# A change to a kernel

A Trainium2 kernel in raw Bass. Each change is traced through the code before it is run; then its result is given, and at the end why.

## The inputs

The reference program's inputs, by name, type and shape:

~~~text
x: float32 [3125, 64]
src: int32 [100000]
dst: int32 [100000]
edge_attr_64: float32 [100000, 64]
L0_gnn_Wq: float32 [64, 256]
L0_gnn_Wk: float32 [64, 256]
L0_gnn_Wv: float32 [64, 256]
L0_gnn_Wo: float32 [256, 64]
L0_gnn_gamma: float32 [64]
L0_gnn_beta: float32 [64]
L1_gnn_W0: float32 [3, 64, 64]
L1_gnn_b0: float32 [64]
L1_gnn_W1: float32 [3, 64, 64]
L1_gnn_b1: float32 [64]
L2_gnn_W1: float32 [64, 128]
L2_gnn_b1: float32 [128]
L2_gnn_ln_g: float32 [128]
L2_gnn_ln_b: float32 [128]
L2_gnn_W2: float32 [128, 64]
L2_gnn_b2: float32 [64]
L2_gnn_eps: float32 [1]
L3_gnn_fc_w: float32 [64, 64]
L3_gnn_attn_w: float32 [1, 128]
~~~

## The kernel

This version passes the check below. Parts that the changes do not touch are left out, as marked.

~~~python
from contextlib import ExitStack
import numpy as np
import concourse.bass as bass
import concourse.mybir as mybir
F32 = mybir.dt.float32
BF16 = mybir.dt.bfloat16
I32 = mybir.dt.int32
I16 = mybir.dt.int16
ALU = mybir.AluOpType
ACT = mybir.ActivationFunctionType
AX = mybir.AxisListType
P = 128
N = 3125
D = 64
E = 100000
H = 4
NB = -(-N // P)
NP = NB * P
LAST = N - (NB - 1) * P
TP = 125
T = 8
GE = TP * T
G = E // GE
W = 40
SUB = 16
# ... lines 26 to 32 left out
HK = KEYS // 2
# ... lines 34 to 41 left out
C2 = 40
# ... lines 43 to 47 left out
ROW = D + 2
# ... lines 49 to 58 left out
class Own:
    def __init__(self, eng, sem, base=0):
        self.eng, self.sem, self.base, self.n = eng, sem, base, 0
    def did(self, ins):
        ins.then_inc(self.sem, 1)
        self.n += 1
        return self.n
    def settle(self, step=None):
        self.eng.wait_ge(self.sem, self.base + (step or self.n))
    def step(self, ins):
        self.did(ins)
        self.settle()
def over(ap, shape):
    return ap.unsqueeze(2).to_broadcast(shape)
# ... lines 73 to 86 left out
def root(nc, st, b):
    return nc.scalar.activation(st[:, 3, 0:b], st[:, 2, 0:b], ACT.Sqrt)
def prepare(nc, I, S, sb, sem):
    B = S.A
    at = [0]
    def carve(cols, dt=F32):
# ... lines 93 to 95 left out
    X = carve(NB * D).rearrange("p (b f) -> p b f", b=NB)
    Hn = carve(NB * D).rearrange("p (b f) -> p b f", b=NB)
    tmp = carve(NB * D).rearrange("p (b f) -> p b f", b=NB)
# ... lines 99 to 101 left out
    rows = "p (c e) -> p c e"
# ... lines 103 to 110 left out
    HT = carve(NP)
# ... lines 112 to 119 left out
    with nc.Block() as block:
        @block.sync
        def _(sp):
# ... lines 123 to 142 left out
        def _(g):
            own = Own(g, q["ownp"])
            own.did(g.memset(S.ident[:, :], 0.0))
            g.iota(ramp, pattern=[[1, KEYS]], base=0, channel_multiplier=0).then_inc(q["const"], 1)
            g.iota(S.third[:, :], pattern=[[0, 1]], base=0, channel_multiplier=171).then_inc(q["const"], 1)
            for t in range(T):
                op = g.memset(offI[:, t:t + 1], OFF[t])
            op.then_inc(q["const"], 1)
            own.settle()
            g.affine_select(out=S.ident[:, :], in_=S.ident[:, :], compare_op=ALU.not_equal, fill=1.0, base=0,
                            pattern=[[-1, P]], channel_multiplier=1).then_inc(q["const"], 1)
        @block.vector
        def _(v):
# ... lines 156 to 176 left out
                v.sem_inc(q["var"], 1)
# ... lines 178 to 190 left out
        def _(act):
# ... lines 192 to 217 left out
        def _(pe):
# ... lines 219 to 253 left out
def order(nc, I, S, sb, sem):
    B = S.A
    at = [0]
    def carve(cols, dt=F32):
# ... lines 258 to 260 left out
    K = C2 * TC
    src, dst, hiI, pos, cbI = (carve(K, I32)[0:TP, :] for _ in range(5))
    hi = carve(K + TC)[0:TP, :]
    rank, main, over_, xa, xb, t1 = (carve(K)[0:TP, :] for _ in range(6))
# ... lines 265 to 284 left out
    offs, count1, c1 = carve(T), carve(4), carve(4)
# ... lines 286 to 301 left out
    with nc.Block() as block:
        @block.sync
        def _(sp):
            sp.dma_start(src.rearrange("p (c t) -> p c t", t=TC), I["src"].rearrange("(c p t) -> p c t", p=TP, t=TC)).then_inc(q["src"], 16)
            sp.dma_start(dst.rearrange("p (c t) -> p c t", t=TC), I["dst"].rearrange("(c p t) -> p c t", p=TP, t=TC)).then_inc(q["dst"], 16)
            sp.dma_start(dg[0:C2, :], I["dst"].rearrange("(g e) -> g e", g=C2)).then_inc(q["dgrp"], 16)
            sp.dma_start(dg1[0:G, :], I["dst"].rearrange("(g e) -> g e", g=G)).then_inc(q["dgrp1"], 16)
            sp.wait_ge(q["zero"], 1)
            sp.dma_start(S.zrow.unsqueeze(0), zrow[0:1, :]).then_inc(q["zrow"], 16)
            sp.wait_ge(q["d16"], 1)
            sp.dma_start(S.dst16.rearrange("(g e) -> g e", g=G), dg16[0:G, :]).then_inc(q["stored"], 16)
            sp.wait_ge(q["items1"], 1)
            sp.dma_start(S.items.rearrange("(p c) k -> p (c k)", p=P), item1.rearrange("p c k -> p (c k)")).then_inc(q["stored"], 16)
            sp.wait_ge(q["pairs"], 1)
            sp.dma_start(S.pairs.rearrange("(c p t) k -> p c (t k)", p=TP, t=TC),
                         pairs.rearrange("p (c t) k -> p c (t k)", t=TC)).then_inc(q["stored"], 16)
            sp.wait_ge(q["items"], 1)
            sp.dma_start(S.items2.rearrange("(p c) k -> p (c k)", p=P), item.rearrange("p c k -> p (c k)")).then_inc(q["stored"], 16)
            sp.wait_ge(q["pos"], 1)
            sp.dma_start(S.pos, pos).then_inc(q["stored"], 16)
            sp.wait_ge(q["stored"], 80)
        @block.scalar
        def _(act):
            act.wait_ge(q["zrow"], 16)
            n = OVB * ROW // ZL
            act.dma_start(S.sorted[0:OVB, :].rearrange("(n r) c -> n (r c)", n=n),
                          S.zrow.unsqueeze(0).to_broadcast([n, ZL])).then_inc(S.cleared, 16)
        @block.gpsimd
        def _(g):
# ... lines 331 to 363 left out
        def _(v):
# ... lines 365 to 447 left out
            v.sem_inc(q["rows"], 1)
# ... lines 449 to 491 left out
        def _(pe):
# ... lines 493 to 523 left out
def attend(nc, I, S, sb, sem):
    HT = T // 2
# ... lines 526 to 532 left out
    prod = sb("prod", [P, HT * H * D], F32)
    at = sb("at", [P, T, SUB], BF16)
# ... lines 535 to 545 left out
    key, top = (small[0:TP, k, 0:T] for k in range(2))
# ... lines 547 to 556 left out
    with nc.Block() as block:
        @block.sync
        def _(sp):
# ... lines 560 to 582 left out
        def _(g):
# ... lines 584 to 607 left out
        def _(v):
# ... lines 609 to 632 left out
            with v.Fori(0, pairs_of(v)) as j:
                for s in range(2):
# ... lines 635 to 644 left out
                    def products(hf):
                        v.wait_ge(q["scores"], 2 * i + hf + 1)
                        v.wait_ge(q["summed"], 2 * i + hf + 2)
                        for t in range(HT):
                            v.wait_ge(got[s][HT * hf + t], j * 16 + 16)
                        v.tensor_tensor(prod[0:TP, :].rearrange("p (t h f) -> p t h f", t=HT, h=H),
                                        S.ps[0:TP, hf * 1024:(hf + 1) * 1024].rearrange("p (t h f) -> p t h f", t=HT, h=H),
                                        hsrc[0:TP, s, HT * hf:HT * (hf + 1), :].unsqueeze(2).to_broadcast(four),
                                        ALU.mult).then_inc(q["scores_free"], 1)
# ... lines 654 to 657 left out
                    def add_counts(k):
                        part = S.Apad[:, 0:NB * NP].rearrange("p (b n) -> p b n", b=NB)[:, :, bass.ds(b + k * (W // 2), W // 2)]
                        seen = S.ps[:, 2048 + 512 * k:2048 + 512 * k + HK].rearrange("p (w b) -> p b w", b=NB)
# ... lines 661 to 705 left out
        def _(act):
# ... lines 707 to 714 left out
            def rows(n, s, seen):
# ... lines 716 to 741 left out
        def _(pe):
# ... lines 743 to 749 left out
            def weigh(n, s):
                pe.wait_ge(q["u_free"], n + 1)
                pe.wait_ge(q["ao"], n + 1)
                sums = S.ps[0:D, 3072:3072 + H * W]
                pe.matmul(sums, blank[:, 0:D], blank[:, 0:H * W], start=True, stop=False, skip_group_check=True)
                for t in range(T):
                    mm = pe.matmul(sums.rearrange("d (h w) -> d h w", h=H)[:, :, OFF[t]:OFF[t] + SUB], hsrc[0:TP, s, t, :],
                                   AO[0:TP, t, :, :], start=False, stop=(t == T - 1), skip_group_check=True)
                mm.then_inc(q["ao_free"], 1)
                pe.wait_ge(q["ao_free"], n + 2)
                pe.sem_inc(q["u"], 1)
# ... lines 761 to 769 left out
            with pe.Fori(0, n) as j:
                for s in range(2):
# ... lines 772 to 789 left out
                    for t in range(T):
                        pe.wait_ge(q["hot"], T * i + t + 1)
                        k0, k1 = OFF[t] * NB, OFF[t] * NB + SK
                        for k in range(2):
                            c0, c1 = max(k0, k * HK), min(k1, (k + 1) * HK)
# ... lines 795 to 811 left out
def linear_pe(nc, S, q, srcs, XT, weights, width):
    pe = nc.tensor
    K = srcs[0].shape[2]
# ... lines 815 to 838 left out
def spread(nc, I, S, sb, sem):
    f3 = [P, NB, D]
    flat = "p b f -> p (b f)"
    work = sb("w_work", [P, 6144], F32)
    view = lambda a, b: work[:, a:b]
    T0, T1, X = (view(k * NB * D, (k + 1) * NB * D).rearrange("p (b f) -> p b f", f=D) for k in range(3))
# ... lines 845 to 853 left out
    bias = sb("c_b", [P, 2, D], F32)
    zeros = sb("c_zeros", [P, SP3 * D], BF16)
    UN = 5
# ... lines 857 to 860 left out
    GN = 5
    WIDE = GN * P
    es = view(0, 2 * NB * ROW).rearrange("p (s b c) -> p s b c", s=2, b=NB)
# ... lines 864 to 884 left out
    mp = S.R[:, 1500:1500 + GN * SP3 * D].bitcast(BF16).rearrange("p (s b d f) -> p s b d f", s=2, b=GN, d=SP3)
    pidx = S.R[:, 1460:1462]
# ... lines 887 to 893 stand in the diff
    qr = {n: sem("r_" + n) for n in ("load0", "load1", "sc0", "sc1", "packed", "tail", "ready", "carrier", "acarrier")}
    qm = {n: sem("m_" + n) for n in (
# ... lines 896 to 902 stand in the diff
        return S.A[:, r * NP + c * P:r * NP + (c + 1) * P]
    def pairs_of(eng):
# ... lines 905 to 907 left out
    with nc.Block() as block:
        @block.sync
        def _(sp):
            sp.dma_start(T0, S.h0.rearrange("(b p) f -> p b f", p=P)).then_inc(q["h"], 16)
            sp.wait_ge(q["pads"], 1)
            sp.dma_start(X[:, 0:NB - 1, :], I["x"][0:(NB - 1) * P, :].rearrange("(b p) f -> p b f", p=P)).then_inc(q["x"], 16)
# ... lines 914 to 916 left out
            for k, (w, b) in enumerate(((I["L1_gnn_W0"], I["L1_gnn_b0"]), (I["L1_gnn_W1"], I["L1_gnn_b1"]))):
                sp.dma_start(Wc[:, k, :, :], w.rearrange("k i o -> i k o")).then_inc(qc["w"], 16)
                sp.dma_start(bias[:, k, :], b.unsqueeze(0).to_broadcast([P, D])).then_inc(qc["w"], 16)
            sp.wait_ge(S.cleared, 16)
            r = sp.value_load(S.ovn[0:1, 2:3], min_val=0, max_val=E)
            sp.dma_start(S.sorted[bass.ds(r + OVB, P), :], S.zrow[0:ROW].unsqueeze(0).to_broadcast([P, ROW])).then_inc(qr["tail"], 16)
            def half(c, hf):
                sp.dma_start(load[0:TP, hf, :, 0:D],
                             I["edge_attr_64"][bass.ds(c * CE, CE), :].rearrange("(p t) f -> p t f", t=TC)[:, hf * HALF:(hf + 1) * HALF, :]
                             ).then_inc(qr[f"load{hf}"], 16)
                sp.dma_start(pr[0:TP, hf, :, :],
                             S.pairs[bass.ds(c * CE, CE), :].rearrange("(p t) k -> p t k", t=TC)[:, hf * HALF:(hf + 1) * HALF, :]
                             ).then_inc(qr[f"load{hf}"], 16)
# ... lines 930 to 943 stand in the diff
            g.iota(rampI, pattern=[[1, P]], base=1, channel_multiplier=0).then_inc(qm["consti"], 1)
            g.iota(hiI, pattern=[[P, NB]], base=0, channel_multiplier=0).then_inc(qm["consti"], 1)
            g.iota(pidxI, pattern=[[0, 1]], base=0, channel_multiplier=1).then_inc(qm["consti"], 1)
            g.wait_ge(qr["tail"], 16)
            with g.Fori(0, C2) as c:
# ... lines 949 to 958 left out
            with g.Fori(0, rest_of(g)) as k:
                g.wait_ge(qm["oidx"], k + 1)
                g.sem_inc(qr["carrier"], 1)
                g.indirect_dma_start(out=ohg, out_offset=None, in_=S.h2[:, :],
                                     in_offset=bass.IndirectOffsetOnAxis(ap=oidx[:, 0:1], axis=0)).then_inc(qm["ohg"], 16)
        @block.tensor
        def _(pe):
            for b in range(NB):
                if b % 8 == 0 and b >= 16:
                    pe.wait_ge(q["hpt_free"], b // 8 - 1)
                mm = pe.transpose(S.ps[:, 3072 + 512 * (b // 8 % 2) + D * (b % 8):3072 + 512 * (b // 8 % 2) + D * (b % 8) + D],
# ... lines 970 to 976 stand in the diff
                for m in range(c):
                    pe.matmul(S.bank[n % 3 * 2][:, m * P:(m + 1) * P], block_at(i, j + m), S.identb[:, :], start=True, stop=True)
# ... lines 979 to 981 left out
            pe.wait_ge(q["back_v"], len(groups))
            pe.wait_ge(q["back_a"], len(groups))
# ... lines 984 to 1017 left out
            pe.sem_inc(qm["sc"], 2)
# ... lines 1019 to 1035 left out
            with pe.Fori(0, pairs_of(pe)) as jj:
                for s in range(2):
# ... lines 1038 to 1057 left out
                    def scatter(n):
# ... lines 1059 to 1065 left out
                        mm.then_inc(qm["sc"], 1)
# ... lines 1067 to 1070 left out
            with pe.Fori(0, rest_of(pe)) as k:
                pe.wait_ge(qm["omsg"], k + 1)
                for b in range(NB):
                    pe.wait_ge(qm["ob"], k * NB + b + 1)
# ... lines 1075 to 1080 stand in the diff
            act.wait_ge(q["var"], 1)
            root(nc, st, NB).then_inc(q["root"], 1)
            act.wait_ge(q["store"], 1)
            act.dma_start(S.xs.rearrange("(p b) f -> p b f", p=P), X).then_inc(q["stored"], 16)
            act.wait_ge(q["var2"], 1)
            root(nc, st, NB).then_inc(q["root2"], 1)
            for n in range(7):
                w = min(512, NP - 512 * n)
                act.wait_ge(q["row"], n + 1)
                act.copy(S.hpT[0:1, 512 * n:512 * n + w], S.bank[n % 6][0:1, 0:w]).then_inc(q["rowc"], 1)
            act.wait_ge(q["rdeg"], 1)
# ... lines 1092 to 1111 left out
            def bring(i, s, g, b):
                act.dma_start(spot[:, s, :], S.items2[bass.ds(i, 1), :].to_broadcast([P, 2])).then_inc(qm[f"spot{s}"], 16)
                act.dma_start(hw[:, s, :, :], S.h3[bass.ds(b, P)]).then_inc(qm[f"hw{s}"], 16)
                act.wait_ge(qr["ready"], g * 2 + 2)
                act.dma_start(es[:, s, :, :], S.sorted[bass.ds(g * SLOTS, SLOTS), :].rearrange("(p b) c -> p b c", p=P)).then_inc(qm[f"es{s}"], 16)
# ... lines 1117 to 1145 left out
        def _(v):
# ... lines 1147 to 1171 left out
            norm_steps(nc, own, T0, T0, T1, st, D, False, turn_of(q, "var", "root"))
            v.wait_ge(q["gam"], 32)
            v.wait_ge(q["x"], 32)
            row = lambda k: gam[:, k, :].unsqueeze(1).to_broadcast(f3)
# ... lines 1176 to 1178 left out
            v.sem_inc(q["store"], 1)
            norm_steps(nc, own, X, T0, T1, st, D, True, turn_of(q, "var2", "root2"))
            tb = T1.rearrange(flat).bitcast(BF16).rearrange("p (b n) -> p b n", n=P)
            wide = [P, NB - 1, P]
# ... lines 1183 to 1190 left out
            v.sem_inc(q["rdeg"], 1)
# ... lines 1192 to 1199 left out
            for c in range(2):
                for k, (src, out) in enumerate(((T0, T1), (T1, T2))):
# ... lines 1202 to 1205 left out
                    v.sem_inc(qc["ready"], 1)
                    sf = src.rearrange(flat)
                    of = out.rearrange(flat)
                    with v.Fori(0, NB // UN) as i:
                        mine = Own(v, p["own"], i * (UN * 3))
                        for m in range(UN):
                            b = i * UN + m
                            cols = bass.ds(i * (UN * D) + m * D, D)
# ... lines 1214 to 1230 left out
                    v.sem_inc(lins[c]["lin_used"], 1)
# ... lines 1232 to 1235 left out
            norm_steps(nc, own, T1, T0, T2, st, D, True, turn_of(qc, "var", "root"))
# ... lines 1237 to 1266 left out
            with v.Fori(0, pairs_of(v)) as jj:
                for s in range(2):
                    i = jj * 2 + s
                    for n in range(GN):
                        k = (5 * s + n) % 2
                        cols = slice(n * GN, (n + 1) * GN)
# ... lines 1273 to 1283 left out
                        v.tensor_tensor(mp[:, k, :, 2, :], msg[:, k, :, :], mp[:, k, :, 1, :], ALU.subtract).then_inc(qm["low"], 1)
# ... lines 1285 to 1287 left out
            v.sem_inc(qm["ob_free"], GN)
            REST = 9
            with v.Fori(0, rest_of(v)) as k:
# ... lines 1291 to 1303 left out
                for b in range(NB):
                    v.wait_ge(qm["ob_free"], k * NB + b + 1)
                    op = v.tensor_scalar(olo[:, b % GN, :], ramp1, own_hi[:, b:b + 1], None, ALU.is_equal).then_inc(qm["ob"], 1)
                v.wait_ge(qm["ob_free"], k * NB + NB + GN)
                v.sem_inc(qm["o_free"], 1)
                mine.step(v.tensor_copy(of[:, 1:2], of[:, 0:1]))
# ... lines 1310 to 1316 stand in the diff
    W1 = sb("l_w1", [D, 2 * D], F32)
    W2 = sb("l_w2", [2 * D, D], F32)
    rows = sb("l_rows", [P, 3, 2 * D], F32)
    b2 = sb("l_b2", [P, D], F32)
    eps = sb("l_eps", [P, 1], F32)
# ... lines 1322 to 1336 stand in the diff
            sp.dma_start(X, S.x2.rearrange(flat, p=P)).then_inc(q["x"], 16)
            sp.dma_start(W1[:, :], I["L2_gnn_W1"]).then_inc(q["w"], 16)
            sp.dma_start(W2[:, :], I["L2_gnn_W2"]).then_inc(q["w"], 16)
            for k, r in enumerate((I["L2_gnn_b1"], I["L2_gnn_ln_g"], I["L2_gnn_ln_b"])):
                sp.dma_start(rows[:, k, :], r.unsqueeze(0).to_broadcast([P, 2 * D])).then_inc(q["w"], 16)
            sp.dma_start(b2[:, :], I["L2_gnn_b2"].unsqueeze(0).to_broadcast([P, D])).then_inc(q["w"], 16)
# ... lines 1343 to 1354 stand in the diff
            pe.transpose(S.bank[0][0:D, 0:D], fc[:, :], S.ident[0:D, 0:D])
            pe.matmul(S.bank[1][0:D, 0:2], fc[:, :], att[:, :], start=True, stop=True).then_inc(q["fct"], 1)
            pe.wait_ge(q["in1"], 1)
            pe.wait_ge(q["w"], 96)
            linear_pe(nc, S, lins[0], [Hm], XT, [W1[:, :]], 2 * D)
            pe.wait_ge(q["in2"], 1)
            linear_pe(nc, S, lins[1], [Y], XT, [W2[:, :]], D)
# ... lines 1362 to 1369 stand in the diff
            act.copy(Wz[:, 0:D], S.bank[0][0:D, 0:D]).then_inc(q["wz"], 1)
            act.copy(Wz[:, D:D + 2], S.bank[1][0:D, 0:2]).then_inc(q["wz"], 1)
            linear_act(nc, S, lins[0], 1, D, XT)
            act.wait_ge(q["var"], 1)
            root(nc, st, NB).then_inc(q["root"], 1)
            linear_act(nc, S, lins[1], 1, 2 * D, XT)
# ... lines 1376 to 1383 stand in the diff
            v.wait_ge(q["h"], 32)
            own.step(v.scalar_tensor_tensor(Y[:, :, 0:D], Hm, eps[:, :], acc, ALU.mult, ALU.add))
            own.step(v.tensor_tensor(Hm, Hm, Y[:, :, 0:D], ALU.add))
            v.sem_inc(q["in1"], 1)
            v.wait_ge(q["w"], 96)
            for b in range(NB):
                v.wait_ge(lins[0]["lin"], b + 1)
                v.tensor_tensor(Y[:, b, :], S.bank[4 + b % 2][:, 0:2 * D], rows[:, 0, :], ALU.add).then_inc(lins[0]["lin_used"], 1)
            v.wait_ge(lins[0]["lin_used"], NB)
            def turn_of(var, done):
                def f():
                    v.sem_inc(q[var], 1)
                    v.wait_ge(q[done], 1)
                return f
            norm_steps(nc, own, Y, Y, tmp, st, 2 * D, False, turn_of("var", "root"))
            row = lambda k: rows[:, k, :].unsqueeze(1).to_broadcast([P, NB, 2 * D])
            own.step(v.tensor_tensor(tmp, tmp, row(1), ALU.mult))
            own.step(v.tensor_tensor(tmp, tmp, row(2), ALU.add))
            own.step(v.tensor_scalar(Y, tmp, 0.0, None, ALU.max))
            v.sem_inc(q["in2"], 1)
            v.wait_ge(q["x"], 16)
            own.step(v.tensor_tensor(X, X, b2[:, :].unsqueeze(1).to_broadcast(f3), ALU.add))
            for b in range(NB):
# ... lines 1407 to 1612 stand in the diff
            return lambda name, shape, dt: stack.enter_context(nc.sbuf_tensor(name, shape, dt))
        taken = []
        def sem(name):
            taken.append(nc.alloc_semaphore(name))
            return taken[-1]
        def dram(name, shape, dt=F32):
            return nc.dram_tensor(name, shape, dt, kind="Internal").ap()
        keep = sb_in(ctx)
        S = Shared()
        S.Apad = keep("A", [P, PAD + NB * NP], BF16)
        S.A = S.Apad[:, PAD:PAD + NB * NP]
        S.ident = keep("ident", [P, P], F32)
        S.identb = keep("identb", [P, P], BF16)
# ... lines 1626 to 1632 stand in the diff
        S.bank = [S.ps[:, 512 * k:512 * (k + 1)] for k in range(8)]
        S.items = dram("items", [P * IC, 2], I32)
        S.h0, S.xs, S.hs, S.x2, S.h2 = (dram(n, [NP, D]) for n in ("h0", "x1", "h1", "x2", "h2"))
        S.edges = dram("edge_table", [G, TP, 5, T])
        S.dst16 = dram("dst_rows", [E], I16)
        S.r3 = dram("r3", [NPW, SP3, H * D], BF16)
        S.h3 = dram("h3", [NP3, SP3, D], BF16)
        S.items2 = dram("items2", [P * IC2, 2], I32)
        S.pairs = dram("edge_pairs", [E, 2])
# ... lines 1642 to 1652 stand in the diff
                more = sb_in(layer0)
                S.Mo = more("Mo", [D, H * D], F32)
                S.ramp = more("ramp", [P, KEYS], I16)
                prepare(nc, I, S, None, sem)
                order(nc, I, S, None, sem)
                S.before = list(taken)
                taken.clear()
                with ExitStack() as scratch:
                    attend(nc, I, S, sb_in(scratch), sem)
# ... lines 1662 to 1671 stand in the diff
def kernel(**inputs):
    import numpy as _np
# ... lines 1674 to 1686 left out
~~~

## The check

Each version is built for the chip and then run in the instruction-level simulator with its race detector on. The run must end, and the outputs must be finite and agree with the reference within bounds. A version can fail by a data race, a semaphore race, a deadlock, NaN or inf, wrong values, a read of memory that it has not written, or a refusal by the build. The simulator fills memory that was never written with NaN and refuses most reads of bytes that still belong to an earlier tile. The race detector takes semaphore waits and drains, with what follows from them, as order. Queue order serves between TensorE's matmuls and transposes, except in the row-tile case below; on another engine it does not order a compute instruction's write after an earlier compute instruction's read, whatever the distance. It also counts as data races, when nothing orders them, two engines on one PSUM bank and 32-partition quadrant, reads included; two matmuls from different row tiles of one tiling mode into one bank and quadrant; and two Pool instructions in which different Q7 cores both read or both write the same 16 partitions, the cores being counted from each operand's start partition. A wait on an engine's compute instruction covers its earlier compute instructions. Most reads of SBUF or PSUM bytes last written under another tensor's name are refused, padding included.

## Change 1, to the kernel above

~~~diff
--- before.py
+++ after.py
@@ -887,7 +887,7 @@
     pidxI = view(5975, 5976).bitcast(I32)
     q = {n: sem("t_" + n) for n in (
         "x", "h", "gam", "own", "pair", "back_v", "back_a", "hpt", "hpt_free", "one", "var", "root", "turned",
-        "rdeg", "rootd", "store", "stored", "var2", "root2", "pads", "all", "row", "rowc")}
+        "rdeg", "rootd", "again", "store", "stored", "var2", "root2", "pads", "all", "row", "rowc")}
     qc = {n: sem("c_" + n) for n in ("w", "ready", "var", "root", "x", "xdone", "hdone", "stored", "blk", "zeros", "own")}
     props = [{n: sem(f"c_{n}{k}") for n in ("prod", "free", "own")} for k in range(4)]
     lins = [{n: sem(f"c_{n}{k}") for n in LINEAR} for k in range(2)]
@@ -896,7 +896,11 @@
         "es0", "es1", "hw0", "hw1", "spot0", "spot1", "const", "consti", "own", "own2", "dl", "bc", "oht", "hg", "x", "hi", "rem", "mid", "low", "lo",
         "sc", "cleared", "oes", "oidx", "ohg", "ob", "ob_free", "omsg", "o_free")}
     spans = [S.bank[k][:, 0:WIDE // 2].bitcast(BF16) for k in range(2)]
-    groups = [(i, j, min(4, NB - j)) for i in range(NB) for j in range(i + 1, NB, 4)]
+    groups = [(i, j, min(4, i - j)) for i in range(1, NB) for j in range(0, i, 4)]
+    kept = [sem(f"t_kept{k}") for k in range(5)]
+    KR = 5 * NP
+    AFTER = 23
+    TAKE = 2
     ACC = 2048
     acc = S.ps[:, ACC:ACC + NB * D].rearrange("p (b f) -> p b f", f=D)
     def block_at(r, c):
@@ -930,14 +934,26 @@
                 sp.dma_start(to[0:TP, hf, :], S.pos[:, bass.ds(c * TC + hf * HALF, HALF)]).then_inc(qr[f"load{hf}"], 16)
             for hf in range(2):
                 half(0, hf)
-            with sp.Fori(0, C2 - 1) as c:
+            def both(c):
                 for hf in range(2):
                     sp.wait_ge(qr[f"sc{hf}"], c * (16 * HALF) + 16 * HALF)
                     sp.sem_inc(qr["ready"], 1)
                     half(c + 1, hf)
+            def again(r):
+                sp.dma_start(S.A[:, bass.ds(r * NP, TAKE * NP)], S.counts[:, bass.ds(r * NP, TAKE * NP)]).then_inc(q["again"], 16)
+            with sp.Fori(0, AFTER) as c:
+                both(c)
+            sp.wait_ge(props[3]["prod"], NB)
+            with sp.Fori(0, NB // TAKE) as c:
+                both(c + AFTER)
+                again(c * TAKE)
+            with sp.Fori(AFTER + NB // TAKE, C2 - 1) as c:
+                both(c)
+            sp.dma_start(S.A[:, (NB - 1) * NP:NB * NP], S.counts[:, (NB - 1) * NP:NB * NP]).then_inc(q["again"], 16)
             for hf in range(2):
                 sp.wait_ge(qr[f"sc{hf}"], C2 * 16 * HALF)
                 sp.sem_inc(qr["ready"], 1)
+            sp.wait_ge(q["again"], 16 * (NB // TAKE + 1))
         @block.gpsimd
         def _(g):
             nc.clear_and_free_semaphores(S.done)
@@ -970,7 +986,10 @@
                                   S.hpT[:, b * P:(b + 1) * P], S.ident[0:D, 0:D])
                 if b % 8 == 7 or b == NB - 1:
                     mm.then_inc(q["hpt"], 1)
+            pe.wait_ge(kept[0], 16)
             for n, (i, j, c) in enumerate(groups):
+                if j == 0 and i % 5 == 0:
+                    pe.wait_ge(kept[i // 5], 16)
                 if n >= 3:
                     pe.wait_ge(q["back_v"], n - 2)
                     pe.wait_ge(q["back_a"], n - 2)
@@ -1075,6 +1094,8 @@
                     pe.matmul(acc[:, b, :], olo[:, b % GN, :], omsg, start=False, stop=False, skip_group_check=True).then_inc(qm["ob_free"], 1)
         @block.scalar
         def _(act):
+            for k in range(5):
+                act.dma_start(S.counts[:, k * KR:(k + 1) * KR], S.A[:, k * KR:(k + 1) * KR]).then_inc(kept[k], 16)
             for n, (i, j, c) in enumerate(groups):
                 act.wait_ge(q["pair"], n + 1)
                 act.copy(S.A[:, i * NP + j * P:i * NP + (j + c) * P], S.bank[n % 3 * 2 + 1][:, 0:c * P]).then_inc(q["back_a"], 1)
@@ -1310,7 +1331,7 @@
                 assert mine.n == REST
 def mlp(nc, I, S, sb, sem):
     f3 = [P, NB, D]
-    X, Hm = (sb(n, f3, F32)[:, :, :] for n in ("l_x", "l_h"))
+    X, Z, Hm = S.X[:, :, :], S.Z, sb("l_h", f3, F32)[:, :, :]
     Y, tmp = (sb(n, [P, NB, 2 * D], F32)[:, :, :] for n in ("l_y", "l_tmp"))
     st = sb("l_st", [P, 4, NB], F32)[:, :, :]
     XT = sb("l_XT", [P, 2, P], F32)
@@ -1322,15 +1343,12 @@
     fc = sb("l_fc", [D, D], F32)
     att = sb("l_att", [D, 2], F32)
     Wz = sb("l_wz", [D, D + 2], F32)
-    esT = sb("l_esT", [NB, P], F32)
     acc = S.ps[:, 2048:2048 + NB * D].rearrange("p (b f) -> p b f", f=D)
-    q = {n: sem("l_" + n) for n in ("x", "h", "w", "w3", "own", "var", "root", "in1", "in2", "in3", "store", "stored",
-                                    "fct", "wz", "var2", "root2", "es", "est", "estc")}
+    q = {n: sem("l_" + n) for n in ("x", "h", "w", "w3", "own", "var", "root", "in1", "in2", "in3", "fct", "wz", "var2", "root2")}
     lins = [{n: sem(f"l_{n}{k}") for n in LINEAR} for k in range(3)]
     with nc.Block() as block:
         @block.sync
         def _(sp):
-            by = "(b p) f -> p b f"
             flat = "(p b) f -> p b f"
             sp.dma_start(Hm, S.h2.rearrange(flat, p=P)).then_inc(q["h"], 16)
             sp.dma_start(eps[:, :], I["L2_gnn_eps"].unsqueeze(0).to_broadcast([P, 1])).then_inc(q["h"], 16)
@@ -1343,12 +1361,6 @@
             sp.dma_start(fc[:, :], I["L3_gnn_fc_w"]).then_inc(q["w3"], 16)
             with nc.allow_non_contiguous_dma(reason="128 values, once"):
                 sp.dma_start(att[:, :], I["L3_gnn_attn_w"].rearrange("o (k c) -> c (o k)", k=2)).then_inc(q["w3"], 16)
-            sp.wait_ge(q["store"], 1)
-            sp.dma_start(S.x3.rearrange(by, p=P), X).then_inc(q["stored"], 16)
-            sp.wait_ge(q["estc"], 1)
-            sp.dma_start(S.z.rearrange(flat, p=P), Y[:, :, 0:D + 2]).then_inc(q["stored"], 16)
-            sp.dma_start(S.es.rearrange("(b p) -> b p", p=P), esT[:, :]).then_inc(q["stored"], 16)
-            sp.wait_ge(q["stored"], 48)
         @block.tensor
         def _(pe):
             pe.wait_ge(q["w3"], 32)
@@ -1362,8 +1374,6 @@
             pe.wait_ge(q["in3"], 1)
             pe.wait_ge(q["wz"], 2)
             linear_pe(nc, S, lins[2], [Hm], XT, [Wz[:, :]], D + 2)
-            pe.wait_ge(q["es"], 1)
-            pe.transpose(S.bank[0][0:NB, 0:P], Y[:, :, D], S.ident[:, :]).then_inc(q["est"], 1)
         @block.scalar
         def _(act):
             act.wait_ge(q["fct"], 1)
@@ -1376,8 +1386,6 @@
             act.wait_ge(q["var2"], 1)
             root(nc, st, NB).then_inc(q["root2"], 1)
             linear_act(nc, S, lins[2], 1, D, XT)
-            act.wait_ge(q["est"], 1)
-            act.copy(esT[:, :], S.bank[0][0:NB, 0:P]).then_inc(q["estc"], 1)
         @block.vector
         def _(v):
             own = Own(v, q["own"])
@@ -1407,206 +1415,173 @@
                 v.wait_ge(lins[1]["lin"], b + 1)
                 v.tensor_tensor(X[:, b, :], X[:, b, :], S.bank[4 + b % 2][:, 0:D], ALU.add).then_inc(lins[1]["lin_used"], 1)
             v.wait_ge(lins[1]["lin_used"], NB)
-            v.sem_inc(q["store"], 1)
             norm_steps(nc, own, X, Hm, tmp[:, :, 0:D], st, D, True, turn_of("var2", "root2"))
             v.sem_inc(q["in3"], 1)
             for b in range(NB):
                 v.wait_ge(lins[2]["lin"], b + 1)
-                v.tensor_copy(Y[:, b, 0:D + 2], S.bank[4 + b % 2][:, 0:D + 2]).then_inc(lins[2]["lin_used"], 1)
+                v.tensor_copy(Z[:, b, :], S.bank[4 + b % 2][:, 0:D + 2]).then_inc(lins[2]["lin_used"], 1)
             v.wait_ge(lins[2]["lin_used"], NB)
-            v.sem_inc(q["es"], 1)
 def gat(nc, I, S, sb, sem, out):
-    CUT = [0, 7, 13, 19, NB]
+    BIG = 1e30
+    CUT = [0, 512, 1024, 1536, 2048, 2560, NP]
     NC = len(CUT) - 1
-    WIDE = 7 * P
-    qrow = sb("g_q", [P, NP], F32)
-    mask = sb("g_mask", [P, WIDE], F32)
-    prob = sb("g_prob", [P, NC, WIDE], F32)
-    Z = sb("g_z", [P, NB, D + 2], F32)
-    low = sb("g_low", [P, 2, WIDE], F32)
-    PT = sb("g_pt", [P, 3, 4 * P], F32)
-    xb = sb("g_x", [P, D], F32)
-    ob = sb("g_o", [P, D], F32)
-    c = sb("g_c", [P, 16], F32)
-    edc = sb("g_ed", [P, NB], F32)
+    BYPOOL = (1, 3, 5)
+    rows = sb("g_rows", [P, 2, NP], F32)
+    wide = sb("g_wide", [P, NP], F32)
+    sc = sb("g_s", [P, 2, NB], F32)
+    run, seen = rows[:, 0, :], rows[:, 1, :].bitcast(BF16).rearrange("p (s n) -> p s n", s=2)
+    r1, r2 = rows[:, 0, :], rows[:, 1, :]
+    oT = rows[0:D + 1, 0, :]
+    top, arg, ref, c1, c2 = (wide[:, k * NB:(k + 1) * NB] for k in range(5))
+    X, Z, A = S.X, S.Z, S.A
+    GR = -(-NB // 4)
     q = {n: sem("g_" + n) for n in (
-        "z", "es", "own", "own2", "clip", "clip_free", "prob", "weigh", "top", "top_free", "high", "pt", "ptc", "pt_used",
-        "num", "num_free", "x", "x_free", "ob", "ob_free", "out", "ready", "mid")}
-    def size(k):
-        return (CUT[k + 1] - CUT[k]) * P
-    GR = -(-NB // 4)
+        "start", "seen", "max", "turned", "top", "cols", "row1", "row2", "got1", "got2",
+        "y", "e", "weigh_v", "weigh_g", "used", "moved_a", "moved_v", "back", "done", "out", "own", "own2", "ownp")}
+    outs = [(0, 7), (7, 14), (14, 21), (21, NB)]
+    home = (7, 0, 1, 2)
+    def bank_of(n):
+        return S.ps[:, 512 * n:512 * n + min(512, NP - 512 * n)]
     with nc.Block() as block:
+        @block.scalar
+        def _(act):
+            for b in range(NB):
+                if b >= 2:
+                    act.wait_ge(q["max"], b)
+                nc.scalar.activation(seen[:, b % 2, :], A[:, b * NP:(b + 1) * NP], ACT.Copy, bias=-BIG / 2, scale=BIG).then_inc(q["seen"], 1)
+            for n in range(GR):
+                act.wait_ge(q["row1"], n + 1)
+                act.copy(r1[:, 512 * n:min(512 * n + 512, NP)], bank_of(n)).then_inc(q["got1"], 1)
+            for b in range(NB):
+                for k in range(NC):
+                    act.wait_ge(q["y"], b * NC + k + 1)
+                    part = wide[:, CUT[k]:CUT[k + 1]]
+                    nc.scalar.activation(part, part, ACT.Exp, bias=sc[:, 1, b:b + 1]).then_inc(q["e"], 1)
+            act.wait_ge(q["used"], NB * NC)
+            for n in (0, 2, 4, 6):
+                act.copy(oT[:, 512 * n:min(512 * n + 512, NP)], bank_of(n)[0:D + 1]).then_inc(q["moved_a"], 1)
+        @block.gpsimd
+        def _(g):
+            own = Own(g, q["ownp"])
+            for b in range(NB):
+                for k in BYPOOL:
+                    part = wide[:, CUT[k]:CUT[k + 1]]
+                    g.wait_ge(q["e"], b * NC + k + 1)
+                    own.step(g.tensor_scalar(part, part, BIG, None, ALU.min))
+                    g.tensor_tensor(part, part, A[:, b * NP + CUT[k]:b * NP + CUT[k + 1]], ALU.mult).then_inc(q["weigh_g"], 1)
+        @block.tensor
+        def _(pe):
+            pe.wait_ge(q["max"], NB + 1)
+            for n in range(GR):
+                for c in range(4 * n, min(4 * n + 4, NB)):
+                    mm = pe.transpose(S.bank[n][:, (c % 4) * P:(c % 4 + 1) * P], run[:, c * P:(c + 1) * P], S.ident[:, :])
+                mm.then_inc(q["turned"], 1)
+            pe.wait_ge(q["cols"], 1)
+            for n in range(GR):
+                for c in range(4 * n, min(4 * n + 4, NB)):
+                    mm = pe.transpose(S.bank[n][:, (c % 4) * P:(c % 4 + 1) * P], c1[:, c:c + 1].to_broadcast([P, P]), S.ident[:, :])
+                mm.then_inc(q["row1"], 1)
+            for n in range(GR):
+                if n >= 1:
+                    pe.wait_ge(q["got1"], n)
+                for c in range(4 * n, min(4 * n + 4, NB)):
+                    mm = pe.transpose(S.bank[(n + 7) % 8][:, (c % 4) * P:(c % 4 + 1) * P], c2[:, c:c + 1].to_broadcast([P, P]), S.ident[:, :])
+                mm.then_inc(q["row2"], 1)
+            pe.wait_ge(q["got1"], GR)
+            pe.wait_ge(q["got2"], GR)
+            by_g = by_v = 0
+            for b in range(NB):
+                for k in range(NC):
+                    if k in BYPOOL:
+                        by_g += 1
+                        pe.wait_ge(q["weigh_g"], by_g)
+                    else:
+                        by_v += 1
+                        pe.wait_ge(q["weigh_v"], by_v)
+                    for c in range(CUT[k], CUT[k + 1], 512):
+                        w = min(512, CUT[k + 1] - c)
+                        mm = pe.matmul(S.ps[0:D + 1, c:c + w], Z[:, b, 0:D + 1], wide[:, c:c + w],
+                                       start=(b == 0), stop=(b == NB - 1))
+                    mm.then_inc(q["used"], 1)
+            pe.wait_ge(q["moved_a"], 4)
+            pe.wait_ge(q["moved_v"], 3)
+            for n, (c0, c1_) in enumerate(outs):
+                for c in range(c0, c1_):
+                    mm = pe.transpose(S.bank[home[n]][:, (c - c0) * (D + 1):(c - c0 + 1) * (D + 1)], oT[:, c * P:(c + 1) * P],
+                                      S.ident[0:D + 1, 0:D + 1])
+                mm.then_inc(q["back"], 1)
+        @block.vector
+        def _(v):
+            v.memset(run, -BIG / 2).then_inc(q["max"], 1)
+            for b in range(NB):
+                v.wait_ge(q["seen"], b + 1)
+                v.wait_ge(q["max"], b + 1)
+                v.scalar_tensor_tensor(run, seen[:, b % 2, :], Z[:, b, D:D + 1], run,
+                                       ALU.min, ALU.max).then_inc(q["max"], 1)
+            own = Own(v, q["own"])
+            own.did(v.tensor_scalar(sc[:, 0, :], Z[:, :, D], 0.99, None, ALU.mult))
+            own.did(v.tensor_scalar(sc[:, 1, :], Z[:, :, D], 0.01, None, ALU.mult))
+            for n in range(GR):
+                c = min(4, NB - 4 * n)
+                v.wait_ge(q["turned"], n + 1)
+                own.did(v.tensor_reduce(top[:, 4 * n:4 * n + c], S.bank[n][:, 0:c * P].rearrange("p (c n) -> p c n", n=P), AX.X, ALU.max))
+            own.settle()
+            own.step(v.tensor_scalar(ref, top, -BIG / 4, BIG / 2, ALU.is_lt, ALU.mult))
+            own.step(v.tensor_tensor(top, top, ref, ALU.add))
+            own.step(v.tensor_tensor(arg, top, Z[:, :, D + 1], ALU.add))
+            own.step(v.scalar_tensor_tensor(ref, arg, 0.01, arg, ALU.mult, ALU.max))
+            own.did(v.tensor_tensor(c1, Z[:, :, D + 1], ref, ALU.subtract))
+            own.step(v.scalar_tensor_tensor(c2, Z[:, :, D + 1], 0.01, ref, ALU.mult, ALU.subtract))
+            own.step(v.memset(Z[:, :, D], 1.0))
+            v.sem_inc(q["cols"], 1)
+            for n in range(GR):
+                v.wait_ge(q["row2"], n + 1)
+                v.tensor_copy(r2[:, 512 * n:min(512 * n + 512, NP)], S.bank[(n + 7) % 8][:, 0:min(512, NP - 512 * n)]).then_inc(q["got2"], 1)
+            v.wait_ge(q["got1"], GR)
+            v.wait_ge(q["got2"], GR)
+            def weigh(n):
+                b, k = n // NC, n % NC
+                if k in BYPOOL:
+                    return
+                part = wide[:, CUT[k]:CUT[k + 1]]
+                v.wait_ge(q["e"], n + 1)
+                v.scalar_tensor_tensor(part, part, BIG, A[:, b * NP + CUT[k]:b * NP + CUT[k + 1]], ALU.min, ALU.mult
+                                       ).then_inc(q["weigh_v"], 1)
+            for n in range(NB * NC):
+                b, k = n // NC, n % NC
+                if n >= NC:
+                    v.wait_ge(q["used"], n - NC + 1)
+                v.scalar_tensor_tensor(wide[:, CUT[k]:CUT[k + 1]], r1[:, CUT[k]:CUT[k + 1]], sc[:, 0, b:b + 1],
+                                       r2[:, CUT[k]:CUT[k + 1]], ALU.add, ALU.max).then_inc(q["y"], 1)
+                if n >= 2:
+                    weigh(n - 2)
+            weigh(NB * NC - 2)
+            weigh(NB * NC - 1)
+            v.wait_ge(q["used"], NB * NC)
+            for n in (1, 3, 5):
+                v.tensor_copy(oT[:, 512 * n:512 * n + 512], bank_of(n)[0:D + 1]).then_inc(q["moved_v"], 1)
+            den = sc.rearrange("p k b -> p (k b)")
+            tmp = wide[:, 0:NB * D].rearrange("p (b f) -> p b f", f=D)
+            for n, (a, z) in enumerate(outs):
+                own = Own(v, q["own2"], n * 5)
+                num = S.bank[home[n]][:, 0:(z - a) * (D + 1)].rearrange("p (c f) -> p c f", f=D + 1)
+                v.wait_ge(q["back"], n + 1)
+                own.step(v.tensor_scalar(den[:, a:z], num[:, :, D], 0.0, None, ALU.is_equal))
+                own.step(v.tensor_tensor(den[:, a:z], den[:, a:z], num[:, :, D], ALU.add))
+                own.step(v.reciprocal(den[:, a:z], den[:, a:z]))
+                own.step(v.tensor_tensor(tmp[:, a:z, :], num[:, :, 0:D], over(den[:, a:z], [P, z - a, D]), ALU.mult))
+                own.step(v.tensor_tensor(X[:, a:z, :], X[:, a:z, :], tmp[:, a:z, :], ALU.add))
+                v.sem_inc(q["done"], 1)
         @block.sync
         def _(sp):
-            sp.dma_start(qrow[:, :], S.es.unsqueeze(0).to_broadcast([P, NP])).then_inc(q["es"], 16)
-            sp.dma_start(Z[:, :, :], S.z.rearrange("(p b) f -> p b f", p=P)).then_inc(q["z"], 16)
-            with sp.Fori(0, NB - 1) as j:
-                sp.wait_ge(q["x_free"], j + 1)
-                sp.dma_start(xb[:, :], S.x3[bass.ds(j * P, P), :]).then_inc(q["x"], 16)
-                sp.wait_ge(q["ob"], j + 1)
-                sp.dma_start(out[bass.ds(j * P, P), :], ob[:, :]).then_inc(q["out"], 16)
-                sp.wait_ge(q["out"], j * 16 + 16)
-                sp.sem_inc(q["ob_free"], 1)
-            sp.wait_ge(q["x_free"], NB)
-            sp.dma_start(xb[:, :], S.x3[(NB - 1) * P:NP, :]).then_inc(q["x"], 16)
-            sp.wait_ge(q["ob"], NB)
-            sp.dma_start(out[(NB - 1) * P:N, :], ob[0:LAST, :]).then_inc(q["out"], 16)
-            sp.wait_ge(q["out"], NB * 16)
-        @block.vector
-        def _(v):
-            own = Own(v, q["own"])
-            v.sem_inc(q["x_free"], 1)
-            v.sem_inc(q["ob_free"], 1)
-            v.sem_inc(q["num_free"], 1)
-            v.sem_inc(q["high"], 2)
-            v.wait_ge(q["es"], 16)
-            own.step(v.tensor_reduce(c[:, 0:1], qrow[:, :], AX.X, ALU.min))
-            own.step(v.tensor_scalar(c[:, 1:2], c[:, 0:1], -1.0, 1.0, ALU.mult, ALU.add))
-            own.step(v.tensor_scalar(qrow[:, :], qrow[:, :], c[:, 1:2], None, ALU.add))
-            v.wait_ge(q["z"], 16)
-            own.step(v.tensor_scalar(edc[:, :], Z[:, :, D + 1], c[:, 1:2], None, ALU.subtract))
-            own.step(v.memset(Z[:, :, D], 1.0))
-            v.sem_inc(q["ready"], 1)
-            BOUND, END = 2 * NC + 6, 4
-            def greatest(mine, j, k):
-                a, n = CUT[k] * P, size(k)
-                mine.did(v.scalar_tensor_tensor(mask[:, 0:n], S.A[:, bass.ds(j * NP + a, n)], 1.0, qrow[:, a:a + n],
-                                                ALU.min, ALU.mult))
-                return lambda: mine.step(v.tensor_reduce(c[:, 4 + k:5 + k], mask[:, 0:n], AX.X, ALU.max))
-            def clip(j, k):
-                a, n = CUT[k] * P, size(k)
-                v.wait_ge(q["clip_free"], j * NC + k + 1)
-                v.tensor_scalar(prob[:, k, 0:n], qrow[:, a:a + n], c[:, 8:9], None, ALU.min).then_inc(q["clip"], 1)
-            def bound(mine, j):
-                v.wait_ge(q["top_free"], j + 1)
-                mine.did(v.tensor_copy(c[:, 11:12], edc[:, bass.ds(j, 1)]))
-                mine.step(v.tensor_reduce(c[:, 8:9], c[:, 4:4 + NC], AX.X, ALU.max))
-                mine.step(v.tensor_tensor(c[:, 12:13], c[:, 8:9], c[:, 11:12], ALU.add))
-                mine.step(v.scalar_tensor_tensor(c[:, 12:13], c[:, 12:13], 0.01, c[:, 12:13], ALU.mult, ALU.max))
-                mine.did(v.tensor_tensor(c[:, 9:10], c[:, 11:12], c[:, 12:13], ALU.subtract))
-                mine.step(v.scalar_tensor_tensor(c[:, 10:11], c[:, 11:12], 0.01, c[:, 12:13], ALU.mult, ALU.subtract))
-                v.sem_inc(q["top"], 1)
-                for k in range(NC - 1):
-                    clip(j, k)
-            def greater(j, k):
-                n = size(k)
-                v.wait_ge(q["prob"], j * NC + k + 1)
-                v.tensor_tensor(prob[:, k, 0:n], prob[:, k, 0:n], low[:, k % 2, 0:n], ALU.max).then_inc(q["high"], 1)
-            def finish(mine, j):
-                v.wait_ge(q["num"], j + 1)
-                num = S.bank[6]
-                mine.step(v.tensor_scalar(c[:, 12:13], num[:, D:D + 1], 0.0, None, ALU.is_equal))
-                mine.step(v.tensor_tensor(c[:, 13:14], num[:, D:D + 1], c[:, 12:13], ALU.add))
-                mine.step(v.reciprocal(c[:, 14:15], c[:, 13:14]))
-                v.wait_ge(q["x"], j * 16 + 16)
-                v.wait_ge(q["ob_free"], j + 1)
-                mine.step(v.scalar_tensor_tensor(ob[:, :], num[:, 0:D], c[:, 14:15], xb[:, :], ALU.mult, ALU.add))
-                v.sem_inc(q["num_free"], 1)
-                v.sem_inc(q["ob"], 1)
-                v.sem_inc(q["x_free"], 1)
-            mine = Own(v, q["own2"])
-            for k in range(NC):
-                reduced = greatest(mine, 0, k)
-                mine.settle()
-                reduced()
-            bound(mine, 0)
-            def weights(mine, j, last_block):
-                for k in range(NC):
-                    reduced = greatest(mine, j + 1, k)
-                    if k == 0:
-                        clip(j, NC - 1)
-                    greater(j, k)
-                    mine.settle()
-                    reduced()
-                    if k == 0 and last_block:
-                        finish(mine, j - 1)
-                bound(mine, j + 1)
-            weights(mine, 0, False)
-            with v.Fori(0, NB - 2) as j:
-                mine = Own(v, q["own2"], j * (BOUND + END) + 2 * BOUND)
-                weights(mine, j + 1, True)
-                assert mine.n == BOUND + END
-            mine = Own(v, q["own2"], NB * BOUND + (NB - 2) * END)
-            clip(NB - 1, NC - 1)
-            for k in range(NC):
-                greater(NB - 1, k)
-            finish(mine, NB - 2)
-            finish(mine, NB - 1)
-        @block.scalar
-        def _(act):
-            act.sem_inc(q["top_free"], 1)
-            act.wait_ge(q["ready"], 1)
-            def exponentials(j, k):
-                n = size(k)
-                if k == 0:
-                    act.wait_ge(q["top"], j + 1)
-                act.wait_ge(q["clip"], j * NC + k + 1)
-                act.wait_ge(q["high"], j * NC + k + 1)
-                nc.scalar.activation(low[:, k % 2, 0:n], prob[:, k, 0:n], ACT.Exp, bias=c[:, 10:11], scale=0.01).then_inc(q["mid"], 1)
-                act.wait_ge(q["mid"], j * NC + k + 1)
-                nc.scalar.activation(prob[:, k, 0:n], prob[:, k, 0:n], ACT.Exp, bias=c[:, 9:10]).then_inc(q["prob"], 1)
-            def bring(j, n0, n1):
-                for n in range(n0, n1):
-                    act.wait_ge(q["pt"], j * GR + n + 1)
-                    w = min(4, NB - 4 * n) * P
-                    act.copy(PT[:, n % 3, 0:w], S.bank[n % 4][:, 0:w]).then_inc(q["ptc"], 1)
-            def of_block(j, more):
-                exponentials(j, 1)
-                exponentials(j, 2)
-                bring(j, 0, 1)
-                exponentials(j, 3)
-                bring(j, 1, 3)
-                act.wait_ge(q["prob"], j * NC + NC)
-                act.sem_inc(q["top_free"], 1)
-                bring(j, 3, 4)
-                if more:
-                    exponentials(j + 1, 0)
-                bring(j, 4, GR)
-            assert NC == 4 and GR == 7
-            exponentials(0, 0)
-            with act.Fori(0, NB - 1) as j:
-                of_block(j, True)
-            of_block(NB - 1, False)
-        @block.gpsimd
-        def _(g):
-            with g.Fori(0, NB) as j:
-                for k in range(NC):
-                    a, n = CUT[k] * P, size(k)
-                    g.wait_ge(q["high"], j * NC + k + 3)
-                    g.tensor_tensor(prob[:, k, 0:n], prob[:, k, 0:n], S.A[:, bass.ds(j * NP + a, n)], ALU.mult).then_inc(q["weigh"], 1)
-        @block.tensor
-        def _(pe):
-            pe.sem_inc(q["clip_free"], NC)
-            pe.wait_ge(q["ready"], 1)
-            with pe.Fori(0, NB) as j:
-                def products(n):
-                    pe.wait_ge(q["ptc"], j * GR + n + 1)
-                    if n == 0:
-                        pe.wait_ge(q["num_free"], j + 1)
-                    for b in range(4 * n, min(4 * n + 4, NB)):
-                        mm = pe.matmul(S.bank[6][:, 0:D + 1], PT[:, n % 3, (b % 4) * P:(b % 4 + 1) * P], Z[:, b, 0:D + 1],
-                                       start=(b == 0), stop=(b == NB - 1))
-                    mm.then_inc(q["pt_used"], 1)
-                for n in range(GR):
-                    for b in range(4 * n, min(4 * n + 4, NB)):
-                        k = max(x for x in range(NC) if CUT[x] <= b)
-                        if b == CUT[k]:
-                            pe.wait_ge(q["weigh"], j * NC + k + 1)
-                        at = (b - CUT[k]) * P
-                        mm = pe.transpose(S.bank[n % 4][:, (b % 4) * P:(b % 4 + 1) * P], prob[:, k, at:at + P], S.ident[:, :])
-                    mm.then_inc(q["pt"], 1)
-                    if n >= 2:
-                        products(n - 2)
-                    done = sum(CUT[k + 1] <= 4 * n + 4 for k in range(NC)) - sum(CUT[k + 1] <= 4 * n for k in range(NC))
-                    if n == GR - 1:
-                        done = 1
-                    if done:
-                        pe.wait_ge(q["pt"], j * GR + n + 1)
-                        pe.sem_inc(q["clip_free"], done)
-                products(GR - 2)
-                products(GR - 1)
-                pe.wait_ge(q["pt_used"], j * GR + GR)
-                pe.sem_inc(q["num"], 1)
+            for n, (a, z) in enumerate(outs):
+                sp.wait_ge(q["done"], n + 1)
+                if z < NB:
+                    sp.dma_start(out[a * P:z * P, :].rearrange("(b p) f -> p b f", p=P), X[:, a:z, :]).then_inc(q["out"], 16)
+                else:
+                    sp.dma_start(out[a * P:(NB - 1) * P, :].rearrange("(b p) f -> p b f", p=P), X[:, a:NB - 1, :]).then_inc(q["out"], 16)
+                    sp.dma_start(out[(NB - 1) * P:N, :], X[0:LAST, NB - 1, :]).then_inc(q["out"], 16)
+            sp.wait_ge(q["out"], 16 * (len(outs) + 1))
 def build(nc, I, out):
     with ExitStack() as ctx:
         def sb_in(stack):
@@ -1626,7 +1601,6 @@
         S.count = keep("count", [1, 3], I32)
         S.third = keep("third", [P, 1], I32)
         S.thirdf = keep("thirdf", [P, 1], F32)
-        S.dinv = keep("dinv", [P, 3, NB], F32)
         S.ovn = keep("ovn", [1, 8], I32)
         S.cleared = nc.alloc_semaphore("cleared")
         S.ps = ctx.enter_context(nc.psum_tensor("ps", [P, 4096], F32))
@@ -1642,11 +1616,10 @@
         S.pos = dram("places", [TP, C2 * TC], I32)
         S.sorted = dram("sorted_edges", [SORTED, ROW])
         S.zrow = dram("zero_row", [ZL])
-        S.x3 = dram("x3", [NP, D])
-        S.z = dram("z", [NP, D + 2])
-        S.es = dram("es", [NP])
+        S.counts = dram("counts", [P, NB * NP], BF16)
         with ExitStack() as graph:
             S.R = sb_in(graph)("R", [P, NPW], F32)
+            S.dinv = sb_in(graph)("dinv", [P, 3, NB], F32)
             S.hpw = S.R[0:D, :]
             S.hpT = S.R[0:D, PAD:NPW]
             with ExitStack() as layer0:
@@ -1662,10 +1635,13 @@
                 S.done = list(taken)
             with ExitStack() as scratch:
                 spread(nc, I, S, sb_in(scratch), sem)
-        with ExitStack() as scratch:
-            mlp(nc, I, S, sb_in(scratch), sem)
-        with ExitStack() as scratch:
-            gat(nc, I, S, sb_in(scratch), sem, out)
+        with ExitStack() as tail:
+            S.X = sb_in(tail)("X", [P, NB, D], F32)
+            S.Z = sb_in(tail)("Z", [P, NB, D + 2], F32)
+            with ExitStack() as scratch:
+                mlp(nc, I, S, sb_in(scratch), sem)
+            with ExitStack() as scratch:
+                gat(nc, I, S, sb_in(scratch), sem, out)
 _INS = ['x', 'src', 'dst', 'edge_attr_64', 'L0_gnn_Wq', 'L0_gnn_Wk', 'L0_gnn_Wv', 'L0_gnn_Wo', 'L0_gnn_gamma',
         'L0_gnn_beta', 'L1_gnn_W0', 'L1_gnn_b0', 'L1_gnn_W1', 'L1_gnn_b1', 'L2_gnn_W1', 'L2_gnn_b1', 'L2_gnn_ln_g',
         'L2_gnn_ln_b', 'L2_gnn_W2', 'L2_gnn_b2', 'L2_gnn_eps', 'L3_gnn_fc_w', 'L3_gnn_attn_w']
~~~

### Trace

1. Hunks in order.
- Spread semaphores: `again` is added, and five `kept` semaphores.
- `groups` turns from j > i to j < i. The constants `KR`, `AFTER` and `TAKE` are added.
- Spread sync: the chunk loop is split in three. `again(r)` loads `S.A` from `S.counts`, and a final wait is added.
- Spread tensor: waits on `kept`.
- Spread scalar: five stores of `S.A` to `S.counts`.
- mlp: `X` and `Z` become shared tensors; the x3, z and es stores and the es transpose go.
- gat: rewritten over `rows`, `wide`, `sc` and eight PSUM banks.
- build: `dinv` moves beside `R`; three DRAM tensors go and `counts` comes; a `tail` stack holds X and Z.

2. Groups. The old list counts ceil((NB-1-i)/4) over i, the new one ceil(i/4) over i = 1..24. The multiset of row lengths 1..24 is the same, so `len(groups)` holds for the two final waits. First: (1,0,1). Middle: (9,8,1). Last: (24,20,4). Each unordered pair of blocks appears once. The act copy writes `i * NP + j * P` to `(j + c) * P`, columns up to 24*128 in row 24, in bounds. The vector half of the exchange is left out; only j and i exchange roles in it.

3. Can a group overwrite a row block before it is saved? Store k covers columns k*16000 to (k+1)*16000, which are rows 5k to 5k+4. PE waits `kept[0]` first, then at (5,0), (10,0), (15,0) and (20,0) waits `kept[i // 5]`. Group (7,4) changes row 7 (`kept[1]` met) and rows below 7 (met earlier). The copies wait `pair`, which PE raises after those waits. Diagonal handling is not printed, and nothing is concluded from it. 5*16000 = 80000 = NB*NP, so `counts` is wholly written.

4. Sync loop counts. 23 trips, then 12 trips with chunks 23..34, then `Fori(35, 39)`: chunks 35..38. Total 39 = C2 - 1, as before. `again` covers rows 0,1 first, 12,13 at c = 6, 22,23 last; row 24 follows alone. That is 13 DMAs, 208 = `16 * (NB // TAKE + 1)`. The shared semaphore is awaited only at its full total, which the Trainium skill's DMA page makes the safe value.

5. Could `sp.wait_ge(props[3]["prod"], NB)` stall for ever? The sync loads for the propagation stand before the chunk loop. While sync waits, only the edge pipeline starves, and the scatter waits on later halves. No printed propagation line needs a later sync chunk. The lines that raise `prod` are left out; its name and the four `props` of two layers by two products fit the last read of A. Its raise follows the `kept` waits on PE, so the store to `counts` also precedes its load.

6. Does gat need the original orientation? The exchange `block_at(i, j + m)` against identity puts each block transposed in the other's place. The old gat kept destinations on partitions and sources in columns. The new one multiplies `Z[:, b, 0:D + 1]` by `wide`, contracting over partitions as sources; columns are destinations. Restoring the untransposed counts matches that. Node order: old es was stored `(b p)`, z flat both ways, x3 `(b p)`; so X[p,b] and Z[p,b] are node b*128+p, and the new output uses `(b p)`.

7. Space. Old gat: 12800+3584+14336+6600+7168+6144+256+256+64+100 = 51308, plus kept `dinv` 300 = 51608. New: `rows` 25600, `wide` 12800, `sc` 200, X 6400, Z 6600 = 51600. Padding to 32 gives 51680 against 51648. Beside A's 160000 bytes this is tight but no larger than the version that built. The mlp stack is about 49.5 KB, smaller.

8. X and Z contents. X is loaded whole by DMA; `v.tensor_copy(Z[:, b, :]` writes all 66 columns for 25 blocks. The removed `store`, `es`, `est` and `estc` signals had their waits removed too. Hm is the norm's output, so X keeps the residual.

9. Maximum phase. `seen` slot b%2 is 6400 bytes of the 12800-byte second row. Act at b = 2 waits `max` 2, raised by step 0, the last reader of slot 0; b = 24 waits 24, raised by step 22. `max` ends at 26 = NB+1, PE's wait. Absent edges give about -5e29, present ones es. Is bf16 rounding of -5e29 harmful? With no in-edge, top plus 5e29 is zero or at most about 1e27. Then exp gives a finite number or zero, times A = 0, and `is_equal` sets the denominator to 1. It comes out as zero either way.

10. Turning phase. PE writes banks 0..6, vector reduces each after `turned`. `cols` follows `own.settle()`, so `row1` may overwrite those banks. `memset(Z[:, :, D], 1.0)` comes after waits on later vector instructions, which cover the last reader of es. `row2` n = 0 uses bank 7; n = 3 uses bank 2 after `got1` 3; n = 6 uses bank 5 after 6. Vector then reads a bank that act has left. Vector's `y` waits both `got` totals, so c1 and c2 inside `wide` have been read by PE. The broadcast source has zero free step; its partition step is a row, as the skill's SBUF page asks.

11. Weighting. c1 = ed - ref and c2 = 0.01ed - ref; max(c1 + 0.99es, c2) + 0.01es is the leaky value minus ref. Vector at n = 6 waits `used` 1, raised after `weigh(0)`, issued at n = 2. At n = 149 it waits 144, needing weigh 143, issued at 145. No cycle. Pool takes k = 1, 3, 5, settles its min before its product, and touches SBUF only. PE's `by_v` and `by_g` each reach 75, equal to the raises. Part 5 splits into 512 and 128 columns, banks 5 and 6; each bank holds one start group, so no `has_written` bits of another group are cleared.

12. Tail. `used` 150 frees rows, wide and all banks. Act moves banks 0,2,4,6, vector 1,3,5: different banks. PE waits 4 and 3, then writes banks 7,0,1,2 with at most 7*65 = 455 columns. Vector reads `home[n]` while PE writes another bank. `own2` bases 0,5,10,15 match five steps. The reciprocal and X add settle before `done`. Output DMAs number 5, final wait 80; the last writes 53 rows.

13. Operand check: each vector instruction in the tail has at most one PSUM tensor input. Act's Copy has immediate bias, Exp a [P,1] bias. `sc.rearrange` acts on a tensor name rather than a slice; the form `tensor.rearrange` is a documented one. Semaphores rise by six in spread, whose total is not printed.

14. Weighing. No printed line breaks. The riskiest access is the reload of `S.A` under the edge loop, closed by `sp.wait_ge(props[3]["prod"], NB)` and by the final `again` wait. Residual doubt lies in unseen diagonal handling and the semaphore total. The forecast is a pass.

Verdict before the run: it passes the check (chance of passing: 77 in 100).

### Result

The version passed the check.

## Why change 1 passed

A near version produced NaN or inf:

~~~text
NonfiniteError: dt.float32@g_wide_set+2560:[[3200, 128], [1, 640]]_acted has 9600 nonfinite elements, 11.71875%
~~~

From that version to this one:

~~~diff
--- before.py
+++ after.py
@@ -1527,4 +1527,6 @@
                 own.did(v.tensor_reduce(top[:, 4 * n:4 * n + c], S.bank[n][:, 0:c * P].rearrange("p (c n) -> p c n", n=P), AX.X, ALU.max))
             own.settle()
+            own.step(v.tensor_scalar(ref, top, -BIG / 4, BIG / 2, ALU.is_lt, ALU.mult))
+            own.step(v.tensor_tensor(top, top, ref, ALU.add))
             own.step(v.tensor_tensor(arg, top, Z[:, :, D + 1], ALU.add))
             own.step(v.scalar_tensor_tensor(ref, arg, 0.01, arg, ALU.mult, ALU.max))
~~~

The easiest place to break is a destination with no in-edge, whose `top` stays at the sentinel. `v.memset(run, -BIG / 2)` starts it at -5e29, and an absent edge's bf16 value rounds to slightly below that, so the maximum remains -5e29.

The near version lacks the two `ref`/`top` lines. There `arg` is about -5e29, the 0.01 branch makes `ref` about -5e27, and `c1` and `c2` become about +5e27. `Exp` overflows.

The message fits. `g_wide_set+2560` with 640 columns is part 5, and 9600 / 128 = 75 columns. NP - N = 3200 - 3125 = 75, so these are likely the padded nodes.

In this version `ALU.is_lt, ALU.mult` yields 5e29 for such a column, and the add returns `top` to 0. `ref` then follows ed alone, and the exponent becomes the leaky value of es + ed, less `ref`, of ordinary size. A is 0 there, so the product is 0, and `is_equal` puts 1 into the denominator.

The rule comes from the message: an activation output with inf stops the run. The later `ALU.min` with `BIG` would clamp inf to 1e30 before the multiply by A, but it stands after `Exp`. What the near version would put out on a chip is not run.

The trace in hindsight. Step 9 decided it: it followed a column with no in-edge through "top plus 5e29", which is the work of the two added lines, though it did not quote them or name the 75 padded columns.

Step 11 is false in a detail: "needing weigh 143, issued at 145". 143 = 23*6 + 5, so k = 5 is in `BYPOOL` and `weigh(143)` returns at once; Pool makes that product. The latest vector product that this wait needs is 142, issued at n = 144, so there is still no cycle.

Step 5 rested on the left-out raises of `prod`, step 2 on the left-out vector half, and step 13 on an unseen semaphore total. The pass settles these doubts for the simulator and the build.

To carry over. When a masked maximum feeds an exponent, follow a column that has no entry, padding included, from the sentinel through the leaky slope to the activation. A clamp or a zero mask placed after `Exp` does not keep its output finite.
